# A change to a kernel

A Trainium2 kernel in Tile. Each change is traced through the code before it is run; then its result is given, and at the end why.

## The kernel

This version passes the check below.

~~~python
from contextlib import ExitStack
import concourse.bass as bass
import concourse.tile as tile
from concourse import bass_utils, mybir
from concourse.bass import ts
from concourse.masks import make_identity
from concourse._compat import with_exitstack
F32 = mybir.dt.float32
BF = mybir.dt.bfloat16
FR = mybir.dt.float32r
AF = mybir.ActivationFunctionType
ALU = mybir.AluOpType
AX = mybir.AxisListType
PSUM = bass.MemoryType.PSUM
DRAM = bass.MemoryType.DRAM
P = 128
NEG = -1.0e30
SCALE_MIN = 1.0011717677116394e-08
EPS = 1.0e-5
EPS_F32 = 1.1920928955078125e-07
@with_exitstack
def perceiver_kernel(
    ctx: ExitStack,
    tc: tile.TileContext,
    x: bass.AP,
    cx: bass.AP,
    wq: bass.AP,
    wk: bass.AP,
    wv: bass.AP,
    wo: bass.AP,
    gq: bass.AP,
    gk: bass.AP,
    w_attn: bass.AP,
    b_attn: bass.AP,
    w_aproj: bass.AP,
    b_aproj: bass.AP,
    w_gu: bass.AP,
    w_fproj: bass.AP,
    out: bass.AP,
):
    nc = tc.nc
    B, S, D = x.shape
    KV, C = cx.shape[1:]
    INNER = wq.shape[1]
    HD = gq.shape[0]
    H = INNER // HD
    G = 2
    HG = H // G
    NT = B * S
    NTT = NT // P
    ND = D // P
    NC = C // P
    NJ = (KV + P - 1) // P
    TAIL = KV - (NJ - 1) * P
    FF = w_fproj.shape[1]
    NF = FF // P
    AH = 16
    AD = D // AH
    W = HG * S
    def rows(j):
        return TAIL if j == NJ - 1 else P
    xf = x.rearrange("b s d -> (b s) d")
    outf = out.rearrange("b s d -> (b s) d")
    nc.scalar.preload_act_table_set("natural_log_exp_and_others")
    const = ctx.enter_context(tc.tile_pool(name="const", bufs=1))
    small = ctx.enter_context(tc.tile_pool(name="small", bufs=4))
    big = ctx.enter_context(tc.tile_pool(name="big", bufs=4))
    wkv = ctx.enter_context(tc.tile_pool(name="wkv", bufs=2))
    dram = ctx.enter_context(tc.tile_pool(name="dram", bufs=1, space=DRAM))
    ident = const.tile([P, P], F32, name="ident")
    make_identity(nc, ident)
    identb = const.tile([P, P], BF, name="identb")
    nc.vector.tensor_copy(identb, ident)
    ones = const.tile([P, 1], F32, name="ones")
    nc.vector.memset(ones, 1.0)
    ones_r = const.tile([P, P], FR, name="ones_r")
    nc.vector.tensor_copy(ones_r, ones.to_broadcast([P, P]))
    eps_t = const.tile([P, 1], F32, name="eps_t")
    nc.vector.memset(eps_t, EPS)
    eps32_t = const.tile([P, 1], F32, name="eps32_t")
    nc.vector.memset(eps32_t, EPS_F32)
    zero_t = const.tile([P, 1], F32, name="zero_t")
    nc.vector.memset(zero_t, 0.0)
    fw = dram.tile([3 * NF, P, 4, P], BF, name="fw")
    def rsqrt_into(dst, src, scale, eps_tile):
        n = dst.shape[0]
        nc.scalar.activation(dst, src, AF.Ln, bias=eps_tile[:n], scale=scale)
        nc.scalar.activation(dst, dst, AF.Exp, bias=zero_t[:n], scale=-0.5)
    def sum_rows(out_, parts):
        for i, part in enumerate(parts):
            nc.tensor.matmul(
                out_, ones_r, part, start=(i == 0), stop=(i == len(parts) - 1)
            )
    def normalise(src, t, work):
        st = small.tile([P, 6], F32, tag="st", name="st")
        nc.vector.bn_stats(st, src[:, t, :])
        mv = small.tile([P, 2], F32, tag="mv", name="mv")
        nc.vector.bn_aggr(mv, st)
        rstd = small.tile([P, 1], F32, tag="rstd", name="rstd")
        rsqrt_into(rstd, mv[:, 1:2], 1.0, eps_t)
        xn = work.tile([P, D], F32, tag="xn", name="xn", bufs=2)
        nc.vector.tensor_scalar(
            xn, src[:, t, :], mv[:, 0:1], rstd, ALU.subtract, ALU.mult
        )
        return xn
    def split(hi, lo, src):
        nc.scalar.copy(hi, src)
        nc.vector.tensor_tensor(lo, src, hi.bitcast(F32), ALU.subtract)
    wk_sb = [wkv.tile([P, NC, HG * HD], F32, tag="w", name=f"wk{g}") for g in range(G)]
    a_sb = [
        [big.tile([P, HG, NT], F32, tag="A", name=f"a{g}{c}") for c in range(NC)]
        for g in range(G)
    ]
    xs = ctx.enter_context(ExitStack())
    ctxp = xs.enter_context(tc.tile_pool(name="ctxp", bufs=1, side="right"))
    cxn, cxT = {}, {}
    def load_context(b, j):
        r = rows(j)
        t = ctxp.tile([P, C], F32, tag="cxn", name="cxn", bufs=16)
        nc.sync.dma_start(t[:r, :], cx[b, j * P : j * P + r, :])
        cxn[b, j] = t
    NB = 4 * NC
    NJF = NJ - 1
    cxB = {}
    def load_blocks(b, q):
        t = ctxp.tile([P, NC, 16, 32], F32, tag="cxB", name="cxB", bufs=2)
        src = cx[b, 4 * q * P : 4 * (q + 1) * P, :].rearrange(
            "(ki kj) (c ci cj) -> ci kj c ki cj", kj=32, c=NC, cj=32
        )
        for i in range(4):
            nc.sync.dma_start(t[32 * i : 32 * i + 32], src[i])
        cxB[b, q] = t
    cxP = const.tile([P, NC, B, TAIL], F32, name="cxP")
    krP = const.tile([P, B, H], F32, name="krP")
    def load_tails(qp):
        t = qp.tile([P, B, C], F32, tag="wq3", name="cxt")
        nc.sync.dma_start(
            t[:TAIL], cx[:, NJF * P :, :].rearrange("b k c -> k b c")
        )
        return t
    def key_roots(ct, g, kr, new_kp, new_ksq):
        r = kr.shape[0]
        ssq = small.tile([P, HG], F32, tag="ssq", name="ssq")
        for p in range(HG // 4):
            kp = new_kp()
            for c in range(NC):
                nc.tensor.matmul(
                    kp[:r].rearrange("p h d -> p (h d)"),
                    ct(c),
                    wk_sb[g][:, c, ts(p, 4 * HD)],
                    start=(c == 0),
                    stop=(c == NC - 1),
                )
            ksq = new_ksq()
            nc.scalar.activation(ksq[:r], kp[:r], AF.Square)
            nc.vector.tensor_reduce(ssq[:r, ts(p, 4)], ksq[:r], AX.X, ALU.add)
        rsqrt_into(kr, ssq[:r], 1.0 / HD, eps_t)
    def tail_roots(i, g, new_kp, new_ksq):
        flat = cxP.rearrange("p c b k -> p c (b k)")
        n0, n1 = i * P, min((i + 1) * P, B * TAIL)
        kr = small.tile([P, HG], F32, tag="krt", name="krt")[: n1 - n0]
        key_roots(lambda c: flat[:, c, n0:n1], g, kr, new_kp, new_ksq)
        for b in range(B):
            a, e = max(n0, b * TAIL), min(n1, (b + 1) * TAIL)
            if a < e:
                nc.sync.dma_start(
                    krP[a - b * TAIL : e - b * TAIL, b, ts(g, HG)], kr[a - n0 : e - n0, :]
                )
    n_tails = (B * TAIL + P - 1) // P
    with tc.tile_pool(name="qphase", bufs=1) as qp, tc.tile_pool(
        name="qps", bufs=2, space=PSUM
    ) as ps:
        cxt = load_tails(qp)
        def load_wk(g, p):
            cols = slice(4 * HD * p, 4 * HD * (p + 1))
            nc.sync.dma_start(
                wk_sb[g][:, :, cols],
                wk[:, g * HG * HD : (g + 1) * HG * HD][:, cols].rearrange(
                    "(c p) n -> p c n", p=P
                ),
            )
        for p in range(HG // 4):
            load_wk(0, p)
        x_sb = qp.tile([P, NTT, D], F32, name="x_sb")
        for t in range(NTT):
            nc.sync.dma_start(x_sb[:, t, :], xf[ts(t, P), :])
        gq_t = const.tile([P, 1], F32, name="gq_t")
        gk_t = const.tile([P, 1], F32, name="gk_t")
        nc.scalar.dma_start(gq_t, gq.rearrange("(p o) -> p o", o=1))
        nc.scalar.dma_start(gk_t, gk.rearrange("(p o) -> p o", o=1))
        wq_sb = []
        def load_wq(i):
            t = qp.tile([P, ND, 4 * HD], F32, tag=f"wq{i}", name=f"wq{i}")
            nc.sync.dma_start(
                t, wq[:, ts(i, 4 * HD)].rearrange("(c p) n -> p c n", p=P)
            )
            wq_sb.append(t)
        load_wq(0)
        load_wq(1)
        for p in range(HG // 4):
            load_wk(1, p)
        load_wq(2)
        load_blocks(0, 0)
        xT = qp.tile([P, ND, NT], F32, name="xT_q")
        gqk = const.tile([P, 1], F32, name="gqk")
        nc.vector.scalar_tensor_tensor(
            gqk, gq_t, float(HD) ** -0.5, gk_t, ALU.mult, ALU.mult
        )
        wkT, qraw, qr = {}, {}, {}
        def transpose_wk(h):
            g, hg = divmod(h, HG)
            tp = ps.tile([P, NC, P], F32, tag="tp", name="tp_wk")
            for c in range(NC):
                nc.tensor.transpose(tp[:, c, :], wk_sb[g][:, c, ts(hg, HD)], ident)
            wkT[h] = qp.tile([P, NC, P], F32, tag="wkT", name="wkT", bufs=3)
            nc.scalar.activation(wkT[h], tp, AF.Copy, scale=gqk)
        def queries(h):
            qps = ps.tile([P, NT], F32, tag="q", name="qps")
            for c in range(ND):
                nc.tensor.matmul(
                    qps,
                    wq_sb[h // 4][:, c, ts(h % 4, HD)],
                    xT[:, c, :],
                    start=(c == 0),
                    stop=(c == ND - 1),
                )
            qraw[h] = qp.tile([P, NT], F32, tag="qraw", name="qraw", bufs=3)
            nc.vector.tensor_copy(qraw[h], qps)
            qsq = qp.tile([P, NT], F32, tag="qsq", name="qsq", bufs=2)
            nc.scalar.activation(qsq, qraw[h], AF.Square)
            qr[h] = [
                qp.tile([P, NT], FR, tag=n_, name=n_, bufs=2) for n_ in ("qhi", "qlo")
            ]
            split(*qr[h], qsq)
        def query_roots(h):
            qss = ps.tile([P, NT], F32, tag="ss", name="qss", bufs=1)
            sum_rows(qss, qr[h])
            qr[h] = qp.tile([P, NT], F32, tag="qr", name="qr", bufs=2)
            rsqrt_into(qr[h], qss, 1.0 / HD, eps_t)
        def score_weights(h):
            g, hg = divmod(h, HG)
            for c in range(NC):
                aps = ps.tile([P, NT], F32, tag="a", name="aps")
                nc.tensor.matmul(aps, wkT[h][:, c, :], qraw[h], start=True, stop=True)
                nc.vector.tensor_tensor(a_sb[g][c][:, hg, :], aps, qr[h], ALU.mult)
            for kept in (wkT, qraw, qr):
                kept.pop(h)
        with tc.manual_schedule(engines={mybir.EngineType.PE}):
            for b in range(B):
                tp = ps.tile([P, NC, P], F32, tag="tp", name="tp_cx")
                for c in range(NC):
                    nc.tensor.transpose(
                        tp[:, c, :TAIL], cxt[:TAIL, b, ts(c, P)], ident[:TAIL, :TAIL]
                    )
                (nc.scalar.copy if b % 2 else nc.vector.tensor_copy)(
                    cxP[:, :, b, :], tp[:, :, :TAIL]
                )
            load_wq(3)
            for i in range(n_tails):
                tail_roots(
                    i,
                    0,
                    lambda: ps.tile([P, 4, HD], F32, tag="a", name="kp"),
                    lambda: qp.tile([P, 4, HD], F32, tag="ksq", name="ksq", bufs=2),
                )
                if i > 0:
                    t = i - 1
                    xn = normalise(x_sb, t, qp)
                    tp = ps.tile([P, ND, P], F32, tag="tp", name="tp_ln")
                    for c in range(ND):
                        nc.tensor.transpose(tp[:, c, :], xn[:, ts(c, P)], ident)
                    nc.scalar.copy(xT[:, :, ts(t, P)], tp)
            transpose_wk(0)
            for h in range(H + 1):
                if h < H:
                    queries(h)
                if h + 1 < H:
                    transpose_wk(h + 1)
                if h > 0:
                    query_roots(h - 1)
                    score_weights(h - 1)
    ps = ctx.enter_context(
        tc.tile_pool(name="ps", bufs=2, space=PSUM, reuse_waits="tile")
    )
    work = ctx.enter_context(tc.tile_pool(name="work", bufs=2))
    fq = xs.enter_context(tc.tile_pool(name="fq", bufs=1, side="right"))
    quantised = {}
    def quantise(u):
        if u < 2 * NF:
            src = w_gu[ts(u, P), :]
        else:
            hb, dt = divmod(u - 2 * NF, ND)
            src = w_fproj[ts(dt, P), ts(hb, 512)]
        wf = fq.tile([P, 512], F32, tag="wf", name="wf", bufs=2)
        nc.sync.dma_start(wf, src)
        aw = fq.tile([P, 8, 64], BF, tag="aw", name="aw")
        nc.scalar.activation(aw.rearrange("p g k -> p (g k)"), wf, AF.Abs)
        sg = fq.tile([P, 8, 64], BF, tag="sg", name="sg")
        nc.scalar.activation(sg.rearrange("p g k -> p (g k)"), wf, AF.Sign)
        tot = small.tile([P, 8], F32, tag="tot", name="tot")
        nc.vector.tensor_reduce(tot, aw, AX.X, ALU.add)
        scl = small.tile([P, 8], BF, tag="scl", name="scl")
        nc.vector.tensor_scalar(scl, tot, 1.0 / 64, SCALE_MIN, ALU.mult, ALU.max)
        thr = small.tile([P, 8], F32, tag="thr", name="thr")
        nc.vector.tensor_scalar(thr, scl, 257.0 / 512, None, ALU.mult)
        m = fq.tile([P, 8, 64], BF, tag="m", name="m")
        nc.vector.tensor_tensor(
            m, aw, thr.unsqueeze(2).to_broadcast([P, 8, 64]), ALU.is_gt
        )
        nd = fq.tile([P, 8, 64], BF, tag="nd", name="nd")
        nc.vector.tensor_tensor(
            nd, aw, scl.unsqueeze(2).to_broadcast([P, 8, 64]), ALU.subtract
        )
        nc.gpsimd.tensor_tensor(nd, aw, nd, ALU.subtract)
        nc.gpsimd.tensor_tensor(m, m, sg, ALU.mult)
        nc.gpsimd.tensor_tensor(m, nd, m, ALU.mult)
        quantised[u] = m
    def put_by(u):
        rf = quantised.pop(u).rearrange("p g k -> p (g k)")
        tp = ps.tile([P, 4, P], BF, tag="m", name="tp_fw")
        for c in range(4):
            nc.tensor.transpose(tp[:, c, :], rf[:, ts(c, P)], identb)
        wT = fq.tile([P, 4, P], BF, tag="wT", name="wT")
        nc.scalar.copy(wT, tp)
        nc.sync.dma_start(fw[u], wT)
    def transpose_context(b, j):
        q, k = divmod(j, 4)
        if (b, q) not in cxB:
            load_blocks(b, q)
        t = ctxp.tile([P, NC, P], F32, tag="cxT", name="cxT", bufs=14)
        for c in range(NC):
            nc.vector.transpose(
                t[:, c, :],
                cxB[b, q][:, c, 4 * k : 4 * k + 4].rearrange("p k j -> p (k j)"),
            )
        cxT[b, j] = t
    NU = B * G
    s_sb, mx, mB, den, rB, yps = {}, {}, {}, {}, {}, {}
    def new_kp():
        return ps.tile([P, 4, HD], F32, tag="k", name="kp")
    def new_ksq():
        return work.tile([P, 4, HD], F32, tag="t2", name="ksq", bufs=12)
    def keys_and_scores(u, j):
        b, g = divmod(u, G)
        r = rows(j)
        if j < NJF:
            ct = cxT[b, j]
            kr = small.tile([P, HG], F32, tag="kr", name="kr")
            key_roots(lambda c: ct[:, c, :], g, kr, new_kp, new_ksq)
        else:
            ct = cxP[:, :, b, :]
            kr = krP[:, b, ts(g, HG)]
        sp = ps.tile([P, HG, S], F32, tag="s", name="sp")
        for c in range(NC):
            nc.tensor.matmul(
                sp[:r],
                ct[:, c, :r],
                a_sb[g][c][:, :, ts(b, S)],
                start=(c == 0),
                stop=(c == NC - 1),
            )
        s = work.tile([P, HG, S], F32, tag="s", name="s", bufs=16)
        nc.vector.tensor_tensor(
            s[:r], sp[:r], kr[:r].unsqueeze(2).to_broadcast([r, HG, S]), ALU.mult
        )
        s_sb[u, j] = s
        if j == 1:
            mx[u] = work.tile([P, HG, S], F32, tag="t2", name="mx", bufs=12)
            nc.vector.tensor_tensor(mx[u], s_sb[u, 0], s, ALU.max)
        elif j > 1:
            nc.vector.tensor_tensor(mx[u][:r], mx[u][:r], s[:r], ALU.max)
    def spread_diag(col):
        hi = small.tile([P, W // P], FR, tag="chi", name="chi", bufs=2)
        nc.vector.tensor_copy(hi, col)
        lo = small.tile([P, W // P], FR, tag="clo", name="clo", bufs=2)
        nc.vector.tensor_tensor(lo, col, hi.bitcast(F32), ALU.subtract)
        dg = []
        for part in (hi, lo):
            d = work.tile([P, W // P, P], FR, tag="t2", name="dg", bufs=12)
            nc.vector.tensor_tensor(
                d,
                ident.unsqueeze(1).to_broadcast([P, W // P, P]),
                part.bitcast(F32).unsqueeze(2).to_broadcast([P, W // P, P]),
                ALU.mult,
            )
            dg.append(d.rearrange("p a k -> p (a k)"))
        return dg
    def spread(parts):
        bp = ps.tile([P, W], F32, tag="m", name="bp")
        sum_rows(bp, parts)
        return bp
    def spread_max(u):
        bp = spread(mB[u])
        mB[u] = work.tile([P, HG, S], F32, tag="t2", name="mB", bufs=12)
        nc.scalar.copy(mB[u].rearrange("p h s -> p (h s)"), bp)
    def find_max(u):
        tp = ps.tile([P, W // P, P], F32, tag="m", name="tp_mx")
        flat = mx[u].rearrange("p h s -> p (h s)")
        for i in range(W // P):
            nc.tensor.transpose(tp[:, i, :], flat[:, ts(i, P)], ident)
        m = small.tile([P, W // P], F32, tag="m4", name="m4")
        nc.vector.tensor_reduce(m, tp, AX.X, ALU.max)
        mB[u] = spread_diag(m)
    def probabilities(u, j):
        r = rows(j)
        s = s_sb[u, j]
        nc.vector.tensor_tensor(s[:r], s[:r], mB[u][:r], ALU.subtract)
        nc.scalar.activation(s[:r], s[:r], AF.Exp, bias=zero_t[:r], scale=1.0)
        if j == 1:
            den[u] = work.tile([P, HG, S], F32, tag="t2", name="den", bufs=12)
            nc.vector.tensor_tensor(den[u], s_sb[u, 0], s, ALU.add)
        elif j > 1:
            nc.vector.tensor_tensor(den[u][:r], den[u][:r], s[:r], ALU.add)
    def weigh_context(u, j):
        b, g = divmod(u, G)
        r = rows(j)
        if j == 0:
            yps[u] = [
                ps.tile([P, HG, S], F32, tag=f"y{c}", name=f"y{c}", bufs=1)
                for c in range(NC)
            ]
        s = s_sb.pop((u, j))
        for c in range(NC):
            nc.tensor.matmul(
                yps[u][c],
                cxn[b, j][:r, ts(c, P)],
                s[:r],
                start=(j == 0),
                stop=(j == NJ - 1),
            )
    def find_sum(u):
        rB[u] = [
            work.tile([P, W], FR, tag="t2", name=f"den{n_}", bufs=12) for n_ in "hl"
        ]
        split(*rB[u], den[u].rearrange("p h s -> p (h s)"))
    def spread_sum(u):
        bp = spread(rB[u])
        rB[u] = work.tile([P, HG, S], F32, tag="t2", name="rB", bufs=12)
        nc.vector.reciprocal(rB[u].rearrange("p h s -> p (h s)"), bp)
    def finish(u):
        b, g = divmod(u, G)
        for c in range(NC):
            nc.vector.tensor_tensor(
                a_sb[g][c][:, :, ts(b, S)], yps[u][c], rB[u], ALU.mult
            )
    AHEAD = 2
    LAG = 2
    NQ = 3 * NF
    tiles = [(b, j) for b in range(B) for j in range(NJ)]
    full = [(b, j) for b, j in tiles if j < NJF]
    tails = [(i, g) for i in range(n_tails) for g in range(1, G)]
    n_tp, n_q = 0, 0
    o_sb, wo_sb = {}, {}
    last = NU - 1
    def load_wv(g):
        t = wkv.tile([P, NC, HG * HD], F32, tag="w", name=f"wv{g}")
        nc.sync.dma_start(
            t, wv[:, ts(g, HG * HD)].rearrange("(c p) n -> p c n", p=P)
        )
        return t
    def load_wo(h):
        wo_sb[h] = work.tile([P, D], F32, tag="s", name="wo", bufs=16)
        nc.sync.dma_start(wo_sb[h], wo[ts(h, HD), :])
    def values(h, tag):
        g, hg = divmod(h, HG)
        vp = ps.tile([P, NT], F32, tag=tag, name="vp")
        for c in range(NC):
            nc.tensor.matmul(
                vp,
                wv_sb[g][:, c, ts(hg, HD)],
                a_sb[g][c][:, hg, :],
                start=(c == 0),
                stop=(c == NC - 1),
            )
        if g == 0:
            o_sb[h] = work.tile([P, NT], F32, tag="og", name="o_h", bufs=HG)
        else:
            o_sb[h] = work.tile([P, NT], F32, tag="t2", name="o_h", bufs=12)
        (nc.scalar.copy if h % 2 else nc.vector.tensor_copy)(o_sb[h], vp)
    def project(op, t, heads):
        for h in heads:
            nc.tensor.matmul(
                op,
                o_sb[h][:, ts(t, P)],
                wo_sb[h],
                start=(h == 0),
                stop=(h == H - 1),
            )
    with tc.manual_schedule(engines={mybir.EngineType.PE}):
        for n in range(NU * NJ):
            u, j = divmod(n, NJ)
            b, g = divmod(u, G)
            if g == 0:
                want = min(b * NJF + j + 1 + AHEAD, len(full))
                while n_tp < want:
                    transpose_context(*full[n_tp])
                    n_tp += 1
            if j > 0 and g == 0:
                load_context(b, j - 1)
                if j == NJF:
                    load_context(b, j)
            keys_and_scores(u, j)
            if 0 < n <= len(tails):
                tail_roots(*tails[n - 1], new_kp, new_ksq)
            if u > 0 and j == 1:
                spread_max(u - 1)
            if u > 0 and j > 0:
                for jp in range(2 * j - 2, min(2 * j, NJ)):
                    probabilities(u - 1, jp)
            uw, jw = divmod(n - NJ - LAG, NJ)
            if uw >= 0:
                weigh_context(uw, jw)
                if jw == NJ - 1:
                    finish(uw)
            if u > 0 and j == 0:
                find_max(u - 1)
            if u > 0 and j == 10:
                find_sum(u - 1)
            if u > 0 and j == 11:
                spread_sum(u - 1)
            if n % 4 == 1 and n_q > 0 and n_q - 1 in quantised:
                put_by(n_q - 1)
            if n % 4 == 2 and n_q < NQ:
                quantise(n_q)
                n_q += 1
            if n == last * NJ + 1:
                wv_sb = [load_wv(0)]
        wv_sb.append(load_wv(1))
        for jw in range(NJ - LAG, NJ):
            weigh_context(last - 1, jw)
        find_max(last)
        finish(last - 1)
        for h in range(HG // 2):
            values(h, "k")
        spread_max(last)
        for h in range(HG // 2, HG):
            values(h, "k")
        x_sb = wkv.tile([P, NTT, D], F32, tag="w", name="x_again")
        nc.sync.dma_start(x_sb, xf.rearrange("(t p) d -> p t d", p=P))
        for j in range(NJ):
            probabilities(last, j)
        n_wo = 0
        for j in range(NJ):
            weigh_context(last, j)
            if j == NJ - 3:
                find_sum(last)
            if j == NJ - 2:
                spread_sum(last)
        for h in range(H):
            load_wo(h)
        wa_qk = big.tile([P, ND, 2 * D], F32, tag="A", name="wa_qk")
        nc.sync.dma_start(
            wa_qk, w_attn[:, 0 : 2 * D].rearrange("(c p) n -> p c n", p=P)
        )
        wa_vp = big.tile([P, 2, ND, D], F32, tag="A", name="wa_vp")
        nc.sync.dma_start(
            wa_vp[:, 0], w_attn[:, 2 * D :].rearrange("(c p) n -> p c n", p=P)
        )
        nc.sync.dma_start(wa_vp[:, 1], w_aproj.rearrange("(c p) n -> p c n", p=P))
        finish(last)
        x1 = x_sb
        ops = {0: ps.tile([P, D], F32, tag="s", name="op")}
        project(ops[0], 0, range(HG))
        for h in range(HG, H):
            values(h, "k")
    xs.close()
    ws = ctx.enter_context(ExitStack())
    blkp = ws.enter_context(
        tc.tile_pool(name="blk", bufs=4, side="right", reuse_waits="tile")
    )
    aw_ = ws.enter_context(
        tc.tile_pool(name="awork", bufs=2, side="right", reuse_waits="tile")
    )
    def blk(shape, name, dtype=F32):
        return blkp.tile(shape, dtype, tag="blk", name=name)
    def t2(shape, name):
        return work.tile(shape, F32, tag="t2", name=name, bufs=12)
    ba = small.tile([P, 2 * ND], F32, tag="ba", name="ba", bufs=1)
    nc.sync.dma_start(ba, b_attn[0 : 2 * D].rearrange("(j p) -> p j", p=P))
    bv = t2([P, D], "bv")
    nc.sync.dma_start(bv, b_attn[2 * D :].partition_broadcast(P))
    bp = t2([P, D], "bp")
    nc.sync.dma_start(bp, b_aproj.partition_broadcast(P))
    mask = t2([P, P], "mask")
    nc.gpsimd.memset(mask, 0.0)
    nc.gpsimd.affine_select(
        out=mask,
        in_=mask,
        pattern=[[-1, P]],
        compare_op=ALU.is_ge,
        fill=NEG,
        base=0,
        channel_multiplier=1,
    )
    nc.gpsimd.memset(mask[S:P, 0:S], NEG)
    wap = wa_vp[:, 1]
    xT_a = blk([P, ND, NT], "xT_a")
    qk = [blk([P, ND, NT], n_) for n_ in ("qa", "ka")]
    v_sb = blk([P, NTT, D], "v_sb")
    x2 = wkv.tile([P, NTT, D], F32, tag="w", name="x2")
    xns, fgu_sb = {}, {}
    def load_fgu(k):
        t = big.tile([P, 8, 4, P], FR, tag="A", name=f"fgu{k}")
        nc.gpsimd.dma_start(
            t.rearrange("p r c h -> p r (c h)"),
            fw[8 * k : 8 * k + 8].rearrange("r p c h -> p r (c h)"),
        )
        fgu_sb[k] = t
    def out_projection(t, heads):
        if heads[0] == 0:
            if t < 2:
                ops[t] = ps.tile([P, D], F32, tag="s", name="op")
            else:
                ops[t] = ps.tile([P, D], F32, tag="y1", name="op", bufs=1)
        project(ops[t], t, heads)
        if heads[-1] == H - 1:
            nc.vector.tensor_tensor(x1[:, t, :], ops.pop(t), x_sb[:, t, :], ALU.add)
            xns[t] = normalise(x1, t, aw_)
    def turn(t, hi, lo=None):
        xn = xns.pop(t)
        tp = ps.tile([P, ND, P], F32, tag="m", name="tp_ln")
        for c in range(ND):
            nc.tensor.transpose(tp[:, c, :], xn[:, ts(c, P)], ident)
        if lo is None:
            nc.scalar.copy(hi[:, :, ts(t, P)], tp)
        else:
            nc.scalar.copy(hi[:, :, ts(t, P)], tp)
            for c in range(ND):
                nc.vector.tensor_tensor(
                    lo[c][:, ts(t, P)],
                    tp[:, c, :],
                    hi[:, c, ts(t, P)].bitcast(F32),
                    ALU.subtract,
                )
    def queries_and_keys(i, j0, cols):
        n = cols.stop - cols.start
        mm = ps.tile([P, NT], F32, tag="s", name="mm_qk")[:, : 2 * n].rearrange(
            "p (j n) -> p j n", j=2
        )
        for j in range(2):
            for c in range(ND):
                nc.tensor.matmul(
                    mm[:, j, :],
                    wa_qk[:, c, ts(ND * i + j0 + j, P)],
                    xT_a[:, c, cols],
                    start=(c == 0),
                    stop=(c == ND - 1),
                )
        bias = ba[:, ND * i + j0 : ND * i + j0 + 2]
        nc.vector.tensor_tensor(
            qk[i][:, j0 : j0 + 2, cols],
            mm,
            bias.unsqueeze(2).to_broadcast([P, 2, n]),
            ALU.add,
        )
    def own_values(t):
        mm = ps.tile([P, D], F32, tag="s", name="mm_v")
        for c in range(ND):
            nc.tensor.matmul(
                mm,
                xT_a[:, c, ts(t, P)],
                wa_vp[:, 0, c, :],
                start=(c == 0),
                stop=(c == ND - 1),
            )
        nc.vector.tensor_tensor(v_sb[:, t, :], mm, bv, ALU.add)
    probs, oTp = {}, {}
    def own_scores(t, rp):
        rs = (2 * rp, 2 * rp + 1)
        sp = {r: ps.tile([P, ND, P], F32, tag="k", name="spa") for r in rs}
        for j in range(ND):
            for r in rs:
                nc.tensor.matmul(
                    sp[r][:, j, :],
                    qk[0][r * AD : (r + 1) * AD, j, ts(t, P)],
                    qk[1][r * AD : (r + 1) * AD, j, ts(t, P)],
                    start=True,
                    stop=True,
                )
        for r in rs:
            if t < NTT - 1:
                e = aw_.tile([P, ND, P], F32, tag="e", name="e", bufs=3)
            else:
                e = t2([P, ND, P], "e")
            nc.vector.scalar_tensor_tensor(
                e,
                sp[r],
                float(AD) ** -0.5,
                mask.unsqueeze(1).to_broadcast([P, ND, P]),
                ALU.mult,
                ALU.add,
            )
            m4 = small.tile([P, ND], F32, tag="m4", name="m4a")
            nc.vector.tensor_reduce(m4, e, AX.X, ALU.max)
            nc.vector.tensor_scalar(m4, m4, -1.0, None, ALU.mult)
            d4 = small.tile([P, ND], F32, tag="d4", name="d4")
            for j in range(ND):
                nc.scalar.activation(
                    e[:, j, :],
                    e[:, j, :],
                    AF.Exp,
                    bias=m4[:, j : j + 1],
                    scale=1.0,
                    accum_out=d4[:, j : j + 1],
                )
            nc.vector.reciprocal(d4, d4)
            nc.vector.tensor_tensor(
                e, e, d4.unsqueeze(2).to_broadcast([P, ND, P]), ALU.mult
            )
            probs[t, r] = e
    def own_weighted(t, rp):
        rs = (2 * rp, 2 * rp + 1)
        eT = {}
        for r in rs:
            e = probs.pop((t, r))
            tp = ps.tile([P, ND, P], F32, tag="m", name="tp_e")
            for j in range(ND):
                nc.tensor.transpose(tp[:, j, :], e[:, j, :], ident)
            eT[r] = aw_.tile([P, ND, P], F32, tag="eT", name="eT")
            nc.scalar.copy(eT[r], tp)
        yield
        if rp == 0:
            oTp[t] = ps.tile([P, ND, P], F32, tag="y0", name="oTp", bufs=1)
        for j in range(ND):
            for r in rs:
                h = 4 * j + r
                nc.tensor.matmul(
                    oTp[t][r * AD : (r + 1) * AD, j, :],
                    v_sb[:, t, ts(h, AD)],
                    eT[r][:, j, :],
                    start=True,
                    stop=True,
                )
    def own_projection(t):
        oT = aw_.tile([P, ND, P], F32, tag="oT", name="oT", bufs=1)
        nc.scalar.copy(oT, oTp.pop(t))
        yield
        mm = ps.tile([P, D], F32, tag="s", name="mm_p")
        for c in range(ND):
            nc.tensor.matmul(
                mm, oT[:, c, :], wap[:, c, :], start=(c == 0), stop=(c == ND - 1)
            )
        nc.gpsimd.tensor_tensor(x1[:, t, :], x1[:, t, :], bp, ALU.add)
        nc.vector.tensor_tensor(x2[:, t, :], mm, x1[:, t, :], ALU.add)
    with tc.manual_schedule(engines={mybir.EngineType.PE}):
        todo = []
        def put(us, f, *args, name=None):
            todo.append((us, f, args, name))
        def fill(us):
            while us > 0 and todo:
                cost, f, args, _ = todo.pop(0)
                f(*args)
                us -= cost
        def need(name):
            while any(x[3] == name for x in todo):
                fill(1e-6)
        def run(gen, us):
            for _ in gen:
                fill(us)
        PAIRS = [range(h, h + 2) for h in range(0, H, 2)]
        for h in PAIRS[HG // 2 :]:
            out_projection(0, h)
        for h in PAIRS:
            out_projection(1, h)
        for h in PAIRS[: HG // 2]:
            out_projection(2, h)
        turn(0, xT_a)
        turn(1, xT_a)
        for j in range(0, ND, 2):
            for i in range(2):
                queries_and_keys(i, j, slice(0, 2 * P))
        own_values(0)
        load_fgu(0)
        load_fgu(NF // 8)
        for h in PAIRS[HG // 2 :]:
            put(1.7, out_projection, 2, h)
        put(3.4, own_values, 1, name="v1")
        put(0.5, turn, 2, xT_a)
        for h in PAIRS[: HG // 2]:
            put(1.7, out_projection, 3, h)
        for j in range(0, ND, 2):
            for i in range(2):
                put(1.8, queries_and_keys, i, j, slice(2 * P, 3 * P))
        todo[-1] = todo[-1][:3] + ("qk2",)
        for h in PAIRS[HG // 2 :]:
            put(1.7, out_projection, 3, h)
        put(3.4, own_values, 2, name="v2")
        put(0.5, turn, 3, xT_a)
        for j in range(0, ND, 2):
            for i in range(2):
                put(1.8, queries_and_keys, i, j, slice(3 * P, 4 * P))
        todo[-1] = todo[-1][:3] + ("qk3",)
        put(0.0, load_fgu, 1)
        put(3.4, own_values, 3, name="v3")
        def split_turn(t):
            xns[t] = normalise(x2, t, aw_)
            turn(t, xT_f, xT_lo)
        pieces = [divmod(i, 2) for i in range(2 * NTT)]
        def scores_of(i):
            if i < len(pieces):
                if pieces[i][0] > 1:
                    need(f"qk{pieces[i][0]}")
                own_scores(*pieces[i])
        scores_of(0)
        for i, (t, rp) in enumerate(pieces[:-2]):
            fill(2.0)
            scores_of(i + 1)
            fill(1.5)
            if t:
                need(f"v{t}")
            run(own_weighted(t, rp), 1.5)
            if i == len(pieces) - 3:
                scores_of(i + 2)
            if rp == 1:
                run(own_projection(t), 1.5)
        need("v3")
        xT_f = blk([P, ND, NT], "xT_f", FR)
        xT_lo = [
            work.tile([P, NT], FR, tag="s", name="xT_lo", bufs=16) for _ in range(ND)
        ]
        xs_ = [xT_f[:, c, :] for c in range(ND)], xT_lo
        load_fgu(NF // 8 + 1)
        for t in range(NTT - 2):
            put(0.5, split_turn, t)
        t = NTT - 1
        run(own_weighted(t, 0), 0.5)
        fill(1e9)
        run(own_weighted(t, 1), 0.5)
        split_turn(t - 1)
        run(own_projection(t), 0.5)
        def gate_or_up(gu, i, r, cols):
            rr = r + i * NF
            for c in range(ND):
                for n_ in range(2):
                    nc.tensor.matmul(
                        gu[:, cols],
                        fgu_sb[rr // 8][:, rr % 8, c, :],
                        xs_[n_][c][:, cols],
                        start=(c == 0 and n_ == 0),
                        stop=(c == ND - 1 and n_ == 1),
                    )
        gu0 = [ps.tile([P, NT], F32, tag=n_, name="gu") for n_ in ("k", "s")]
        for i in range(2):
            gate_or_up(gu0[i], i, 0, slice(0, t * P))
        split_turn(t)
        for i in range(2):
            gate_or_up(gu0[i], i, 0, slice(t * P, NT))
        room = [work.tile([P, NT], FR, tag="s", name="hT", bufs=16) for _ in range(12)]
        room += [work.tile([P, NT], FR, tag="og", name="hT", bufs=HG) for _ in range(HG)]
        for _ in range(3):
            k4 = blk([P, 4, NT], "hT4", FR)
            room += [k4[:, k, :] for k in range(4)]
        hT = [(room[2 * r], room[2 * r + 1]) for r in range(NF)]
        fp_sb = []
        def load_fp(k):
            t = big.tile([P, 8, ND, P], FR, tag="A", name=f"fp{k}")
            u = 2 * NF + 8 * k
            nc.gpsimd.dma_start(
                t.rearrange("p r c h -> p r (c h)"),
                fw[u : u + 8].rearrange("r p c h -> p r (c h)"),
            )
            fp_sb.append(t)
        acc = aw_.tile([P, NT], F32, tag="oT", name="acc", bufs=1)
        for r in range(NF):
            gu = gu0
            if r:
                gu = [ps.tile([P, NT], F32, tag=n_, name="gu") for n_ in ("k", "s")]
                for i in range(2):
                    gate_or_up(gu[i], i, r, slice(0, NT))
            gt = aw_.tile([P, NT], F32, tag="e", name="gt", bufs=3)
            nc.scalar.activation(gt, gu[0], AF.Silu)
            hr = aw_.tile([P, NT], F32, tag="eT", name="hr")
            nc.vector.tensor_tensor(hr, gu[1], gt, ALU.mult)
            split(*hT[r], hr)
            if r == 0:
                nc.scalar.activation(acc, hr, AF.Square)
            else:
                sq = t2([P, NT], "sq")
                nc.scalar.activation(sq, hr, AF.Square)
                nc.gpsimd.tensor_tensor(acc, acc, sq, ALU.add)
            if r == NF // 2 - 1:
                for k in range(NF // 8):
                    load_fp(k)
        for t in range(NTT):
            op = ps.tile([P, D], F32, tag="m", name="fop")
            for r in range(NF):
                w_r = fp_sb[r // 8][:, r // 4 % 2 * 4 : r // 4 % 2 * 4 + 4, r % 4, :]
                for n_ in range(2):
                    nc.tensor.matmul(
                        op,
                        hT[r][n_][:, ts(t, P)],
                        w_r,
                        start=(r == 0 and n_ == 0),
                        stop=(r == NF - 1 and n_ == 1),
                    )
            if t == 0:
                ss = ps.tile([P, NTT], F32, tag="y0", name="ss", bufs=1)
                for k in range(NTT):
                    nc.tensor.matmul(
                        ss[:, k : k + 1], acc[:, ts(k, P)], ones, start=True, stop=True
                    )
                inv = small.tile([P, NTT], F32, tag="inv", name="inv")
                rsqrt_into(inv, ss, 1.0 / FF, eps32_t)
            y = t2([P, D], "fy")
            nc.vector.scalar_tensor_tensor(
                y, op, inv[:, t : t + 1], x2[:, t, :], ALU.mult, ALU.add
            )
            nc.sync.dma_start(outf[ts(t, P), :], y)
_INS = [
    "x",
    "ctx_1024",
    "L0_xattn_Wq",
    "L0_xattn_Wk",
    "L0_xattn_Wv",
    "L0_xattn_Wo",
    "L0_xattn_gq",
    "L0_xattn_gk",
    "L0_attn_w_attn",
    "L0_attn_b_attn",
    "L0_attn_w_proj",
    "L0_attn_b_proj",
    "L0_ffn_w_gate_up",
    "L0_ffn_w_proj",
]
_OUTS = [((8, 64, 512), "float32")]
def kernel(**inputs):
    import numpy as _np
    import concourse.bacc as _bacc
    import concourse.tile as _tile
    from concourse import mybir as _mybir
    from concourse.bass_utils import run_bass_kernel_spmd as _run
    nc = _bacc.Bacc("TRN2", target_bir_lowering=False, num_devices=1)
    arrays, args = {}, []
    for name in _INS:
        a = _np.ascontiguousarray(inputs[name])
        arrays[f"in_{name}_dram"] = a
        args.append(nc.dram_tensor(f"in_{name}_dram", a.shape, _mybir.dt.from_np(a.dtype), kind="ExternalInput").ap())
    for i, (shape, dtype) in enumerate(_OUTS):
        dt = _mybir.dt.from_np(_np.dtype(dtype))
        args.append(nc.dram_tensor(f"out_{i}_dram", shape, dt, kind="ExternalOutput").ap())
    with _tile.TileContext(nc) as tc:
        perceiver_kernel(tc, *args)
    r = _run(nc, [arrays], core_ids=[0])
    got = tuple(r.results[0][f"out_{i}_dram"] for i in range(len(_OUTS)))
    return got[0]
~~~

## The check

Each version is built for the chip and then run in the instruction-level simulator with its race detector on. The run must end, and the outputs must be finite and agree with the reference within bounds. A version can fail by a data race, a semaphore race, a deadlock, NaN or inf, wrong values, a read of memory that it has not written, or a refusal by the build. The simulator fills memory that was never written with NaN and refuses most reads of bytes that still belong to an earlier tile. Tile gives a tile its slot at its first write; tiles of one tag take their slots in the order in which the code first writes them, while other ready work may be reordered; a deadlock over slots is found when the kernel is built. The race detector takes semaphore waits and drains, with what follows from them, as order. Queue order serves between TensorE's matmuls and transposes, except in the row-tile case below; on another engine it does not order a compute instruction's write after an earlier compute instruction's read, whatever the distance. It also counts as data races, when nothing orders them, two engines on one PSUM bank and 32-partition quadrant, reads included; two matmuls from different row tiles of one tiling mode into one bank and quadrant; and two Pool instructions in which different Q7 cores both read or both write the same 16 partitions, the cores being counted from each operand's start partition. A wait on an engine's compute instruction covers its earlier compute instructions. Most reads of SBUF or PSUM bytes last written under another tensor's name are refused, padding included.

## Change 1, to the kernel above

~~~diff
--- before.py
+++ after.py
@@ -113,18 +113,19 @@
     ]
     xs = ctx.enter_context(ExitStack())
     ctxp = xs.enter_context(tc.tile_pool(name="ctxp", bufs=1, side="right"))
+    CXN = 6
     cxn, cxT = {}, {}
-    def load_context(b, j):
-        r = rows(j)
-        t = ctxp.tile([P, C], F32, tag="cxn", name="cxn", bufs=16)
+    def load_context(u, j):
+        b, r = u // G, rows(j)
+        t = ctxp.tile([P, C], F32, tag="cxn", name="cxn", bufs=CXN)
         nc.sync.dma_start(t[:r, :], cx[b, j * P : j * P + r, :])
-        cxn[b, j] = t
+        cxn[u, j] = t
     NB = 4 * NC
     NJF = NJ - 1
     cxB = {}
     def load_blocks(b, q):
-        t = ctxp.tile([P, NC, 16, 32], F32, tag="cxB", name="cxB", bufs=2)
-        src = cx[b, 4 * q * P : 4 * (q + 1) * P, :].rearrange(
+        t = ctxp.tile([P, NC, 8, 32], F32, tag="cxB", name="cxB", bufs=3)
+        src = cx[b, 2 * q * P : 2 * (q + 1) * P, :].rearrange(
             "(ki kj) (c ci cj) -> ci kj c ki cj", kj=32, c=NC, cj=32
         )
         for i in range(4):
@@ -200,7 +201,8 @@
         for p in range(HG // 4):
             load_wk(1, p)
         load_wq(2)
-        load_blocks(0, 0)
+        for q in range(3):
+            load_blocks(0, q)
         xT = qp.tile([P, ND, NT], F32, name="xT_q")
         gqk = const.tile([P, 1], F32, name="gqk")
         nc.vector.scalar_tensor_tensor(
@@ -323,42 +325,65 @@
         wT = fq.tile([P, 4, P], BF, tag="wT", name="wT")
         nc.scalar.copy(wT, tp)
         nc.sync.dma_start(fw[u], wT)
-    def transpose_context(b, j):
-        q, k = divmod(j, 4)
-        if (b, q) not in cxB:
-            load_blocks(b, q)
-        t = ctxp.tile([P, NC, P], F32, tag="cxT", name="cxT", bufs=14)
-        for c in range(NC):
-            nc.vector.transpose(
-                t[:, c, :],
-                cxB[b, q][:, c, 4 * k : 4 * k + 4].rearrange("p k j -> p (k j)"),
-            )
-        cxT[b, j] = t
+    cxS = {}
+    def transpose_context(b, q):
+        for k in range(q, min(q + 2, NJF // 2)):
+            if (b, k) not in cxB:
+                load_blocks(b, k)
+        t = ctxp.tile([P, NC, 2 * P], F32, tag="cxT", name="cxT", bufs=7)
+        nc.vector.transpose(
+            t.rearrange("p c k -> p (c k)"),
+            cxB[b, q].rearrange("p c k j -> p (c k j)"),
+        )
+        cxT[b, q] = t
+        (a11, a12), (a21, a22) = [
+            [t[:, c, ts(i, P)] for c in range(NC)] for i in range(2)
+        ]
+        sums = work.tile([P, 4, P], F32, tag="og", name="cxS", bufs=HG)
+        s1, s2, s3, s4 = [sums[:, i, :] for i in range(4)]
+        eng = nc.gpsimd if (b, q) != (0, 0) else nc.vector
+        eng.tensor_tensor(s1, a21, a22, ALU.add)
+        eng.tensor_tensor(s3, a11, a21, ALU.subtract)
+        eng.tensor_tensor(s2, s1, a11, ALU.subtract)
+        eng.tensor_tensor(s4, a12, s2, ALU.subtract)
+        cxS[b, q] = s1, s2, s3, s4
+    wkS = {}
+    def weight_sums(g, eng):
+        (b11, b12), (b21, b22) = [
+            [wk_sb[g][:, c, ts(i, 4 * HD)] for i in range(2)] for c in range(NC)
+        ]
+        t = fq.tile([P, 3, 4 * HD], F32, name=f"wkS{g}")
+        t1, t2_, n4 = [t[:, i, :] for i in range(3)]
+        eng.tensor_tensor(t1, b12, b11, ALU.subtract)
+        eng.tensor_tensor(t2_, b22, t1, ALU.subtract)
+        eng.tensor_tensor(b12, b22, b12, ALU.subtract)
+        eng.tensor_tensor(n4, b21, t2_, ALU.subtract)
+        wkS[g] = b11, b21, b22, t1, t2_, b12, n4
     NU = B * G
     s_sb, mx, mB, den, rB, yps = {}, {}, {}, {}, {}, {}
     def new_kp():
         return ps.tile([P, 4, HD], F32, tag="k", name="kp")
     def new_ksq():
         return work.tile([P, 4, HD], F32, tag="t2", name="ksq", bufs=12)
-    def keys_and_scores(u, j):
+    def scores(u, j):
         b, g = divmod(u, G)
         r = rows(j)
-        if j < NJF:
-            ct = cxT[b, j]
-            kr = small.tile([P, HG], F32, tag="kr", name="kr")
-            key_roots(lambda c: ct[:, c, :], g, kr, new_kp, new_ksq)
-        else:
-            ct = cxP[:, :, b, :]
-            kr = krP[:, b, ts(g, HG)]
         sp = ps.tile([P, HG, S], F32, tag="s", name="sp")
         for c in range(NC):
+            if j < NJF:
+                ct = cxT[b, j // 2][:, c, ts(j % 2, P)]
+            else:
+                ct = cxP[:, c, b, :]
             nc.tensor.matmul(
                 sp[:r],
-                ct[:, c, :r],
+                ct,
                 a_sb[g][c][:, :, ts(b, S)],
                 start=(c == 0),
                 stop=(c == NC - 1),
             )
+        return sp
+    def scale_scores(u, j, sp, kr):
+        r = rows(j)
         s = work.tile([P, HG, S], F32, tag="s", name="s", bufs=16)
         nc.vector.tensor_tensor(
             s[:r], sp[:r], kr[:r].unsqueeze(2).to_broadcast([r, HG, S]), ALU.mult
@@ -369,6 +394,71 @@
             nc.vector.tensor_tensor(mx[u], s_sb[u, 0], s, ALU.max)
         elif j > 1:
             nc.vector.tensor_tensor(mx[u][:r], mx[u][:r], s[:r], ALU.max)
+    def pair_of_tiles(u, q, between):
+        b, g = divmod(u, G)
+        (a11, a12), (_, a22) = [
+            [cxT[b, q][:, c, ts(i, P)] for c in range(NC)] for i in range(2)
+        ]
+        s1, s2, s3, s4 = cxS[b, q]
+        b11, b21, b22, t1, t2_, t3, n4 = wkS[g]
+        ssq = small.tile([P, 2, HG], F32, tag="ssq2", name="ssq2")
+        def bank(tag, name):
+            return ps.tile([P, 4 * HD], F32, tag=tag, name=name)
+        def kept(name):
+            return work.tile([P, 4 * HD], F32, tag="t2", name=name, bufs=12)
+        def product(out_, a, w, start):
+            nc.tensor.matmul(
+                out_, a, w, start=start, stop=True, skip_group_check=not start
+            )
+        def squares(i, half, k):
+            for h in range(4):
+                nc.scalar.activation(
+                    k[:, ts(h, HD)],
+                    k[:, ts(h, HD)],
+                    AF.Square,
+                    accum_out=ssq[:, i, 4 * half + h : 4 * half + h + 1],
+                )
+        p_u = bank("k", "p_u")
+        product(p_u, a11, b11, True)
+        p1 = kept("p1")
+        nc.scalar.copy(p1, p_u)
+        between(0)
+        product(p_u, s2, t2_, False)
+        u2 = kept("u2")
+        nc.scalar.copy(u2, p_u)
+        p_5 = bank("k", "p_5")
+        product(p_5, s1, t1, True)
+        p5 = kept("p5")
+        nc.scalar.copy(p5, p_5)
+        between(1)
+        product(p_u, s3, t3, False)
+        c22 = kept("c22")
+        nc.vector.tensor_tensor(c22, p_u, p5, ALU.add)
+        p_2 = bank("m", "p_2")
+        product(p_2, a12, b21, True)
+        c11 = kept("c11")
+        nc.vector.tensor_tensor(c11, p_2, p1, ALU.add)
+        squares(0, 0, c11)
+        sp = [scores(u, 2 * q)]
+        product(p_u, a22, n4, False)
+        squares(1, 0, p_u)
+        squares(1, 1, c22)
+        product(p_5, s4, b22, False)
+        c12 = kept("c12")
+        nc.vector.tensor_tensor(c12, p_5, u2, ALU.add)
+        squares(0, 1, c12)
+        between(2)
+        sp.append(scores(u, 2 * q + 1))
+        kr = ssq.rearrange("p i h -> p (i h)")
+        rsqrt_into(kr, kr, 1.0 / HD, eps_t)
+        for i in range(2):
+            scale_scores(u, 2 * q + i, sp[i], ssq[:, i, :])
+    def load_contexts(k):
+        nonlocal n_cx
+        while n_cx < min(k, NU * NJ):
+            u, j = divmod(n_cx, NJ)
+            load_context(u, j)
+            n_cx += 1
     def spread_diag(col):
         hi = small.tile([P, W // P], FR, tag="chi", name="chi", bufs=2)
         nc.vector.tensor_copy(hi, col)
@@ -423,7 +513,7 @@
         for c in range(NC):
             nc.tensor.matmul(
                 yps[u][c],
-                cxn[b, j][:r, ts(c, P)],
+                cxn[u, j][:r, ts(c, P)],
                 s[:r],
                 start=(j == 0),
                 stop=(j == NJ - 1),
@@ -443,13 +533,12 @@
             nc.vector.tensor_tensor(
                 a_sb[g][c][:, :, ts(b, S)], yps[u][c], rB[u], ALU.mult
             )
-    AHEAD = 2
     LAG = 2
     NQ = 3 * NF
     tiles = [(b, j) for b in range(B) for j in range(NJ)]
-    full = [(b, j) for b, j in tiles if j < NJF]
+    pairs = [(b, q) for b in range(B) for q in range(NJF // 2)]
     tails = [(i, g) for i in range(n_tails) for g in range(1, G)]
-    n_tp, n_q = 0, 0
+    n_tp, n_q, n_cx = 0, 0, 0
     o_sb, wo_sb = {}, {}
     last = NU - 1
     def load_wv(g):
@@ -487,46 +576,59 @@
                 stop=(h == H - 1),
             )
     with tc.manual_schedule(engines={mybir.EngineType.PE}):
-        for n in range(NU * NJ):
+        weight_sums(0, nc.vector)
+        for n in [u * NJ + 2 * q for u in range(NU) for q in range(NJF // 2 + 1)]:
             u, j = divmod(n, NJ)
             b, g = divmod(u, G)
+            q = j // 2
+            step = u * (NJF // 2 + 1) + q
             if g == 0:
-                want = min(b * NJF + j + 1 + AHEAD, len(full))
+                want = min(b * (NJF // 2) + q + 2, len(pairs))
                 while n_tp < want:
-                    transpose_context(*full[n_tp])
+                    transpose_context(*pairs[n_tp])
                     n_tp += 1
-            if j > 0 and g == 0:
-                load_context(b, j - 1)
-                if j == NJF:
-                    load_context(b, j)
-            keys_and_scores(u, j)
-            if 0 < n <= len(tails):
-                tail_roots(*tails[n - 1], new_kp, new_ksq)
-            if u > 0 and j == 1:
-                spread_max(u - 1)
-            if u > 0 and j > 0:
-                for jp in range(2 * j - 2, min(2 * j, NJ)):
+            load_contexts(n - NJ - LAG + CXN)
+            def weigh(k):
+                uw, jw = divmod(k - NJ - LAG, NJ)
+                if uw >= 0:
+                    weigh_context(uw, jw)
+                    if jw == NJ - 1:
+                        finish(uw)
+            if j == NJF:
+                weigh(n)
+                scale_scores(u, j, scores(u, j), krP[:, b, ts(g, HG)])
+                if n == NJF:
+                    weight_sums(1, nc.gpsimd)
+                continue
+            def between(i):
+                if i < 2:
+                    weigh(n + i)
+                if i == 1:
+                    if u > 0 and q == 0:
+                        find_max(u - 1)
+                    if u > 0 and q == 5:
+                        spread_sum(u - 1)
+                    if step % 2 == 1 and step // 2 in quantised:
+                        put_by(step // 2)
+                if i == 2 and u > 0 and q == 0:
+                    spread_max(u - 1)
+            if u > 0 and q == 5:
+                find_sum(u - 1)
+            pair_of_tiles(u, q, between)
+            if u > 0 and q < 5:
+                for jp in range(3 * q - (q > 0), min(3 * q + 2, NJ)):
                     probabilities(u - 1, jp)
-            uw, jw = divmod(n - NJ - LAG, NJ)
-            if uw >= 0:
-                weigh_context(uw, jw)
-                if jw == NJ - 1:
-                    finish(uw)
-            if u > 0 and j == 0:
-                find_max(u - 1)
-            if u > 0 and j == 10:
-                find_sum(u - 1)
-            if u > 0 and j == 11:
-                spread_sum(u - 1)
-            if n % 4 == 1 and n_q > 0 and n_q - 1 in quantised:
-                put_by(n_q - 1)
-            if n % 4 == 2 and n_q < NQ:
+            if u == 0:
+                for i in range(2 * q, min(2 * q + 2, len(tails))):
+                    tail_roots(*tails[i], new_kp, new_ksq)
+            if step % 2 == 0 and n_q < NQ:
                 quantise(n_q)
                 n_q += 1
-            if n == last * NJ + 1:
+            if u == last and q == 1:
                 wv_sb = [load_wv(0)]
         wv_sb.append(load_wv(1))
         for jw in range(NJ - LAG, NJ):
+            load_contexts((last - 1) * NJ + jw + CXN)
             weigh_context(last - 1, jw)
         find_max(last)
         finish(last - 1)
@@ -541,6 +643,7 @@
             probabilities(last, j)
         n_wo = 0
         for j in range(NJ):
+            load_contexts(last * NJ + j + CXN)
             weigh_context(last, j)
             if j == NJ - 3:
                 find_sum(last)
~~~

### Trace

1. Hunks in order.
 - `load_context` is keyed by `(u, j)`; tag `cxn` goes from 16 to 6 buffers.
 - `cxB` becomes `[P, NC, 8, 32]` with 3 buffers; three blocks are preloaded.
 - `transpose_context` works on pairs, `cxT` has 7 buffers of doubled size, and `cxS` sums are put in tag `og`.
 - `weight_sums` adds `wkS{g}` in `fq` and overwrites `b12` inside `wk_sb`.
 - `keys_and_scores` splits into `scores` and `scale_scores`; `pair_of_tiles` uses PSUM tags `k`, `m`, `s` and work tag `t2`.
 - `load_contexts` is new, and `weigh_context` reads `cxn[u, j]`.
 - The main loop steps by pairs, with `step`, `weigh`, `between` and a `continue` at `j == NJF`; the tail loops call `load_contexts`.

2. Sizes. `HG * S` fills a bank of 512, so HG = 8, G = 2, H = 16, NU = 16, NC = 2. The old loop used `j == 11` and blocks of four tiles, and the new one covers probabilities only up to index 13; this gives NJ = 13, NJF = 12. `room` has 12 + 8 + 12 = 32 entries for `2 * NF`, so NF = 16 and NQ = 48.

3. Space. In KiB: `cxn` 16 to 6, `cxB` 8 to 6, `cxT` 14 to 14, `wkS` +12, net 0. In `small`, tag `kr` (4 × 32 B) goes and `ssq2` (4 × 64 B) comes, +128 B. The main phase holds big 64, wkv 16, work 72, ctxp 26, fq 21 = 199 KiB. The later phase holds 64 + 16 + 72 + blk 32 + awork 16 = 200 KiB with the same `const` and `small`, so the added 128 B raises the peak by 128 B: 200 × 1024 = 204,800, plus const about 5,980 (about 6,180 padded) and small about 1,820, is about 212,800 against about 208 KiB. It fits by this sum.

4. Is the algebra right? U = P1, then + s2·t2, then + s3·t3, then + a22·n4 with n4 = b21 − t2. That is the Winograd form: c11 = P1 + P2, c22 = U3 + P5, c21 = U3 − P4, c12 = U2 + P5 + P3. `b12` is read for `t1` before `b12 = b22 - b12` replaces it, and serves as t3. The form matches block by block.

5. Can `p_u` be accumulated into after a `stop=True` and a read? The Trainium skill's PSUM page states that a matmul without `first_mm` adds where the bit is set, that `last_mm` has no effect, and that a synchronised mid-group read is allowed. The first product covers all 512 columns and 128 partitions, so the bits are set. Tile orders the ScalarE and VectorE reads against the later matmuls in that bank.

6. Does overwriting `wk_sb[1]` hurt the tails? TAIL is such that n_tails = 5 (NTT = 4 layer-norm trips need i up to 4). With `range(2 * q, min(2 * q + 2, len(tails)))` the tails go out at q = 0, 1, 2 of u = 0; `weight_sums(1, nc.gpsimd)` is at `n == NJF`, later. The first reader of `wkS[1]` is u = 1.

7. `cxn` ring. At n, loads reach index n − 10 and need index n − 16 weighed; `weigh(k)` consumes k − 15, and k = n − 1 precedes. First: n = 15 has indices 0..5 loaded and weighs 0. End: k = 199 loads index 198 over 192, which `weigh(207)` consumed. No cycle.

8. `s` has 16 slots: index n + 1 needs n − 15, weighed in `between(0)` or by `weigh(n)` at the tail. `t2` with u at q = 0, before `spread_max`: mx, rB, two dg, p1, u2, p5, c22, c11, c12, 10 of 12. `cxT`: index 6b + 7 is traced at (2b, q = 6) and needs (b, 0), read last at (2b + 1, q = 0); PE does not need the new tile before then, so other work goes ahead and the slot is freed. `og`: 6b + 7 needs 6b − 1, already finished.

9. Probabilities run 0–1, 2–4, 5–7, 8–10, 11–12 over q = 0..4, ahead of the weighing of 0–1 at q = 1, 2–3 at q = 2 and so on. `find_sum` and `spread_sum` at q = 5 precede `finish` at the next unit's q = 0. `ssq2` gets all 16 columns from the four `squares` calls before `rsqrt_into` reads it.

10. The quantised weights: is every `fw[u]` still written? `quantise(n_q)` runs at even `step`, but below the `continue` of `j == NJF`. `put_by(step // 2)` runs at odd `step` inside `between`, which is called only from `pair_of_tiles`. There are 7 steps per u.
 - u = 0: step 0 quantises 0, 1 puts 0, 2 quantises 1, 3 puts 1, 4 quantises 2, 5 puts 2. Step 6 is q = 6 and even: the `continue` skips the quantise, n_q stays 3.
 - u = 1: step 7 tests `3 in quantised`, false. Step 8 quantises 3. Step 9 tests 4, false. Step 10 quantises 4. Step 11 tests 5, false. Step 12 quantises 5. Step 13 is q = 6, with no `between`.
 - u = 2: step 14 quantises 6; step 15 tests 7, false; step 16 quantises 7; step 17 tests 8, false; step 18 quantises 8; step 19 tests 9, false; step 20 is skipped.

11. Does the index ever catch up? Quantising gains 3 units per 7 steps, `step // 2` gains 3.5, so the tested index stays above every quantised one. By u = 15 all 48 units are quantised (3 × 16), but at step 111 at most the test would be 55. No later line drains `quantised`; after the loop nothing calls `put_by`. Hence `fw[0..2]` are written and `fw[3..47]` never.

12. Could this block the build instead? Tag `m` in `fq` has one buffer, but an unput `m` has the Pool multiply as last accessor and is released. No wait hangs on the missing puts.

13. The reader: `load_fgu(0)` does `nc.gpsimd.dma_start(..., fw[8 * k : 8 * k + 8]...)`, units 0..7, of which 3..7 hold no written bytes. `load_fgu(2)`, units 16..23, is wholly unwritten. These weights feed `gate_or_up`, and NaN would follow into `out`.

14. Weighing: the algebra, rings and slots closed; the put index is certain to miss on every schedule. The first thing met is the DMA's read of DRAM never written; NaN is only its consequence. Failure by an unwritten read is forecast.

Verdict before the run: it reads memory that it has not written, or goes out of bounds (chance of passing: 4 in 100).

### Result

The version produced NaN or inf.

~~~text
NonfiniteError: fw_87 has 327680 nan elements, 62.5%
~~~

## Trying a fix

Steps 10, 11 and 13 found this. One unit of `fw` holds 65,536 elements, so 327680 is five units and 62.5% of eight: units 3..7 of `load_fgu(0)`. The repair must put each quantised unit, including those pending at `j == NJF`, before the next quantise.

~~~diff
--- before.py
+++ after.py
@@ -600,4 +600,6 @@
                 if n == NJF:
                     weight_sums(1, nc.gpsimd)
+                if n_q - 1 in quantised:
+                    put_by(n_q - 1)
                 continue
             def between(i):
@@ -609,6 +611,6 @@
                     if u > 0 and q == 5:
                         spread_sum(u - 1)
-                    if step % 2 == 1 and step // 2 in quantised:
-                        put_by(step // 2)
+                    if step % 2 == 1 and n_q - 1 in quantised:
+                        put_by(n_q - 1)
                 if i == 2 and u > 0 and q == 0:
                     spread_max(u - 1)
~~~

Even u quantises at q = 0, 2, 4 and puts at 1, 3, 5; odd u quantises at 1, 3, 5 and puts at 2, 4, 6. That makes 48 of each, and every put precedes the next write of the single `m` buffer. No allocation is added. The new PE transposes could expose an ordering fault, and the later feed-forward phase now meets finite weights for the first time, so wrong values remain possible. Chance of passing: 88 in 100.

The patched version passed the check.

The pass confirms that `fw` is written before it is read, and the check found no second fault behind it; the patched version was not run on a chip. This cures the fault and keeps all of the change, with no added wait for order's sake. The put in the `j == NJF` branch was not tested alone. Quantising at even `q` below 6 and putting `n_q - 1` at odd `q` would be another repair: by the code, each u would then put its own three units. Changing the quantise condition alone would leave the test of `step // 2` wrong.

## Why change 1 failed

The check's rule decides: memory that was never written holds NaN, and Tile can order a read behind a write only where the code has that write. `nc.sync.dma_start(fw[u], wT)` in `put_by` is the only write to `fw`. The original kernel tested and put `n_q - 1`, the counter that `quantise` advances, and had no `continue` to skip either call. A chip would be harmed: by the code, 45 of 48 weight blocks would be whatever DRAM held.

The trace in hindsight. Steps 10 and 13 and the conclusion of step 11 held and reached the cause before the run.

Step 14 forecast "an unwritten read" as the report; the check named NaN in `fw` itself. Step 13's NaN in `out` was never reached.

Step 11's "at step 111 at most the test would be 55" is off: step 111 is q = 6 and has no `between`; the last test is at step 109 and gives 54.

Steps 2, 3 and 6 rest partly on shapes that are not printed; step 3's constant of about 5,980 bytes needs a guessed TAIL. The failing version built, which settles step 3's doubt about space and step 12's about slots. The pass of the patched version bears out steps 4 to 9 as far as the check reaches.

To carry over. When a rewritten loop drives a producer by a counter and its consumer by the loop index, run both through one full period, skipped trips included, and check that every unit is consumed before the later read.
